# Rebalancing work between engines in the fused two-layer kernel: first group's head normalisation, the last expert sum, the order of one output matmul, and a two-bank MLP epilogue

A Trainium2 kernel in raw Bass, reviewed for correctness before it was run.

## The reference

~~~python
import numpy as np
import jax
import jax.numpy as jnp
def _softmax(x, axis=-1):
    return jax.nn.softmax(x, axis=axis)
def _gelu(x):
    return jax.nn.gelu(x, approximate=True)
def _silu(x):
    return jax.nn.silu(x)
def _sigmoid(x):
    return jax.nn.sigmoid(x)
def _layernorm(x, axis=-1, eps=1e-05):
    m = jnp.mean(x, axis=axis, keepdims=True)
    v = jnp.var(x, axis=axis, keepdims=True)
    return (x - m) / jnp.sqrt(v + eps)
def _scatter_add(tgt, idx, src, axis=0):
    return tgt.at[idx].add(src)
def _segment_sum(src, seg, n):
    return jax.ops.segment_sum(src, seg, n)
kernel_name = 'mk_xattn_ffn_d2_seqx_r8_e5055e'
def setup_inputs(seed: int=0):
    np.random.seed(seed)
    _w = jnp.asarray
    def _rec_inputs():
        import jax
        import jax.numpy as jnp
        _rk = jax.random.key(seed)
        x = -0.0005207 + 1.001 * jax.random.normal(jax.random.fold_in(_rk, 1), (32, 128, 128), jnp.float32)
        _lenS = 128 - jax.random.randint(jax.random.fold_in(_rk, 7), (32,), 0, max(1, 128 // 4) + 1, jnp.int32)
        _lenS2 = 128 - jax.random.randint(jax.random.fold_in(_rk, 8), (32,), 0, max(1, 128 // 4) + 1, jnp.int32)
        _ctx_1024P = jax.random.normal(jax.random.fold_in(_rk, 11), (32, 16, 128), jnp.float32)
        _ctx_1024c = jax.random.dirichlet(jax.random.fold_in(_rk, 511), 0.3 * jnp.ones((16,), jnp.float32), (32, 128))
        _ctx_1024t = jnp.einsum('bsk,bkd->bsd', _ctx_1024c, _ctx_1024P)
        _ctx_1024t = _ctx_1024t * jax.lax.rsqrt(jnp.mean(jnp.square(_ctx_1024t)) + 1e-12) * 0.953939
        ctx_1024 = -0.000514642 + 1.00011 * (_ctx_1024t + 0.3 * jax.random.normal(jax.random.fold_in(_rk, 611), (32, 128, 128), jnp.float32))
        return (x, ctx_1024)
    x, ctx_1024 = _rec_inputs()
    def _L0_xattn_setup():
        import jax, jax.numpy as jnp
        import numpy as np
        DIM = 128
        HEADS = 8
        HEAD_DIM = DIM // HEADS
        TAU = HEAD_DIM ** 0.5
        BS, SEQ = (1, 256)
        key = jax.random.key(seed)
        kq, kk, kv, kb = jax.random.split(key, 4)
        q = jax.random.normal(kq, (BS, SEQ, DIM), jnp.float32)
        k = jax.random.normal(kk, (BS, SEQ, DIM), jnp.float32)
        v = jax.random.normal(kv, (BS, SEQ, DIM), jnp.float32)
        Wi_w = jnp.zeros((HEADS, 3 * DIM), jnp.float32)
        Wi_b = 0.1 * jax.random.normal(kb, (HEADS,), jnp.float32)
        Wf_w = jnp.zeros((HEADS, 3 * DIM), jnp.float32)
        Wf_b = jnp.linspace(3.0, 6.0, HEADS, dtype=jnp.float32)
        gn_w = jnp.ones((DIM,), jnp.float32)
        gn_b = jnp.zeros((DIM,), jnp.float32)
        return {'q': q, 'k': k, 'v': v, 'Wi_w': Wi_w, 'Wi_b': Wi_b, 'Wf_w': Wf_w, 'Wf_b': Wf_b, 'gn_w': gn_w, 'gn_b': gn_b}
    _L0_xattn_all = _L0_xattn_setup()
    _L0_xattn_in = {k: v for k, v in _L0_xattn_all.items() if k in ('Wi_w', 'Wi_b', 'Wf_w', 'Wf_b', 'gn_w', 'gn_b')}
    del _L0_xattn_all
    def _L0_ffn_setup():
        import jax, jax.numpy as jnp
        import numpy as np
        NUM_EXPERTS = 8
        TOP_K = 2
        D_MODEL = 128
        D_FF = 512
        B, S = (2, 256)
        key = jax.random.key(seed)
        k1, k2, k3, k4 = jax.random.split(key, 4)
        scale_in = 1.0 / np.sqrt(D_MODEL)
        scale_ff = 1.0 / np.sqrt(D_FF)
        return {'hidden_states': jax.random.normal(k1, (B, S, D_MODEL), dtype=jnp.float32), 'gate_w': jax.random.normal(k2, (D_MODEL, NUM_EXPERTS), dtype=jnp.float32) * scale_in, 'w1': jax.random.normal(k3, (NUM_EXPERTS, D_MODEL, D_FF), dtype=jnp.float32) * scale_in, 'w2': jax.random.normal(k4, (NUM_EXPERTS, D_FF, D_MODEL), dtype=jnp.float32) * scale_ff}
    _L0_ffn_all = _L0_ffn_setup()
    _L0_ffn_in = {k: v for k, v in _L0_ffn_all.items() if k in ('gate_w', 'w1', 'w2')}
    del _L0_ffn_all
    def _L1_xattn_setup():
        import jax, jax.numpy as jnp
        import numpy as np
        HIDDEN = 128
        HEADS = 16
        HEAD_DIM = 64
        key = jax.random.key(seed)
        ks = jax.random.split(key, 7)
        B, Q, K = (2, 256, 512)
        s = 1.0 / np.sqrt(HIDDEN)
        return {'query': jax.random.normal(ks[0], (B, Q, HIDDEN), dtype=jnp.float32), 'key': jax.random.normal(ks[1], (B, K, HIDDEN), dtype=jnp.float32), 'value': jax.random.normal(ks[2], (B, K, HIDDEN), dtype=jnp.float32), 'w_q': jax.random.normal(ks[3], (HIDDEN, HEADS * HEAD_DIM), dtype=jnp.float32) * s, 'w_k': jax.random.normal(ks[4], (HIDDEN, HEADS * HEAD_DIM), dtype=jnp.float32) * s, 'w_v': jax.random.normal(ks[5], (HIDDEN, HEADS * HEAD_DIM), dtype=jnp.float32) * s, 'w_o': jax.random.normal(ks[6], (HEADS * HEAD_DIM, HIDDEN), dtype=jnp.float32) * s}
    _L1_xattn_all = _L1_xattn_setup()
    _L1_xattn_in = {k: v for k, v in _L1_xattn_all.items() if k in ('w_q', 'w_k', 'w_v', 'w_o')}
    del _L1_xattn_all
    def _L1_ffn_setup():
        import jax, jax.numpy as jnp
        import numpy as np
        D_MODEL = 128
        M = 64
        INNER = 16
        key = jax.random.key(seed)
        ks = jax.random.split(key, 9)
        def init(k, shape, fan_in):
            bound = 1.0 / np.sqrt(fan_in)
            return jax.random.uniform(k, shape, jnp.float32, -bound, bound)
        x = jax.random.normal(ks[0], (16, 512, D_MODEL), dtype=jnp.float32)
        Win = init(ks[1], (D_MODEL, M), D_MODEL)
        bin_ = init(ks[2], (M,), D_MODEL)
        W1 = init(ks[3], (M, INNER), 1)
        b1 = init(ks[4], (M, INNER), 1)
        W2 = init(ks[5], (M, INNER), INNER)
        b2 = init(ks[6], (M,), INNER)
        Wout = init(ks[7], (M, D_MODEL), M)
        bout = init(ks[8], (D_MODEL,), M)
        return {'x': x, 'Win': Win, 'bin_': bin_, 'W1': W1, 'b1': b1, 'W2': W2, 'b2': b2, 'Wout': Wout, 'bout': bout}
    _L1_ffn_all = _L1_ffn_setup()
    _L1_ffn_in = {k: v for k, v in _L1_ffn_all.items() if k in ('Win', 'bin_', 'W1', 'b1', 'W2', 'b2', 'Wout', 'bout')}
    del _L1_ffn_all
    return {'x': x, 'ctx_1024': ctx_1024, 'L0_xattn_Wi_w': _L0_xattn_in['Wi_w'], 'L0_xattn_Wi_b': _L0_xattn_in['Wi_b'], 'L0_xattn_Wf_w': _L0_xattn_in['Wf_w'], 'L0_xattn_Wf_b': _L0_xattn_in['Wf_b'], 'L0_xattn_gn_w': _L0_xattn_in['gn_w'], 'L0_xattn_gn_b': _L0_xattn_in['gn_b'], 'L0_ffn_gate_w': _L0_ffn_in['gate_w'], 'L0_ffn_w1': _L0_ffn_in['w1'], 'L0_ffn_w2': _L0_ffn_in['w2'], 'L1_xattn_w_q': _L1_xattn_in['w_q'], 'L1_xattn_w_k': _L1_xattn_in['w_k'], 'L1_xattn_w_v': _L1_xattn_in['w_v'], 'L1_xattn_w_o': _L1_xattn_in['w_o'], 'L1_ffn_Win': _L1_ffn_in['Win'], 'L1_ffn_bin_': _L1_ffn_in['bin_'], 'L1_ffn_W1': _L1_ffn_in['W1'], 'L1_ffn_b1': _L1_ffn_in['b1'], 'L1_ffn_W2': _L1_ffn_in['W2'], 'L1_ffn_b2': _L1_ffn_in['b2'], 'L1_ffn_Wout': _L1_ffn_in['Wout'], 'L1_ffn_bout': _L1_ffn_in['bout']}
def reference(x, ctx_1024, L0_xattn_Wi_w, L0_xattn_Wi_b, L0_xattn_Wf_w, L0_xattn_Wf_b, L0_xattn_gn_w, L0_xattn_gn_b, L0_ffn_gate_w, L0_ffn_w1, L0_ffn_w2, L1_xattn_w_q, L1_xattn_w_k, L1_xattn_w_v, L1_xattn_w_o, L1_ffn_Win, L1_ffn_bin_, L1_ffn_W1, L1_ffn_b1, L1_ffn_W2, L1_ffn_b2, L1_ffn_Wout, L1_ffn_bout):
    import jax
    import jax.numpy as jnp
    def _L0_xattn_ref(q, k, v, Wi_w, Wi_b, Wf_w, Wf_b, gn_w, gn_b):
        import jax, jax.numpy as jnp
        import numpy as np
        DIM = 128
        HEADS = 8
        HEAD_DIM = DIM // HEADS
        TAU = HEAD_DIM ** 0.5
        BS, SEQ = (1, 256)
        bs, seq, dim = q.shape
        gate_in = jnp.concatenate([q, k, v], axis=-1)
        itilde = jnp.einsum('bsd,hd->bhs', gate_in, Wi_w) + Wi_b[None, :, None]
        ftilde = jnp.einsum('bsd,hd->bhs', gate_in, Wf_w) + Wf_b[None, :, None]
        csum = jnp.cumsum(jax.nn.log_sigmoid(ftilde), axis=-1)
        Fmat = csum[..., :, None] - csum[..., None, :]
        mask = jnp.tril(jnp.ones((seq, seq), dtype=bool))
        F_act = jnp.where(mask, Fmat, -jnp.inf)
        Dtilde = F_act + itilde[..., None, :]
        max_d = jnp.max(Dtilde, axis=-1, keepdims=True)
        D = jnp.exp(Dtilde - max_d)
        qh = q.reshape(bs, seq, HEADS, HEAD_DIM).transpose(0, 2, 1, 3)
        kh = k.reshape(bs, seq, HEADS, HEAD_DIM).transpose(0, 2, 1, 3)
        vh = v.reshape(bs, seq, HEADS, HEAD_DIM).transpose(0, 2, 1, 3)
        Ctilde = jnp.einsum('bhid,bhjd->bhij', qh, kh) * D / TAU
        maxit = jnp.maximum(jnp.abs(jnp.sum(Ctilde, axis=-1, keepdims=True)), jnp.exp(-max_d))
        Htilde = jnp.einsum('bhij,bhjd->bhid', Ctilde, vh) / (maxit + 1e-06)
        x = Htilde.transpose(0, 2, 1, 3).reshape(bs * seq, HEADS, HEAD_DIM)
        mean = jnp.mean(x, axis=-1, keepdims=True)
        var = jnp.var(x, axis=-1, keepdims=True)
        xn = (x - mean) / jnp.sqrt(var + 1e-05)
        out = xn.reshape(bs * seq, DIM) * gn_w + gn_b
        return out.reshape(bs, seq, DIM)
    def _L0_ffn_ref(hidden_states, gate_w, w1, w2):
        import jax, jax.numpy as jnp
        import numpy as np
        NUM_EXPERTS = 8
        TOP_K = 2
        D_MODEL = 128
        D_FF = 512
        B, S = (2, 256)
        b, s, d = hidden_states.shape
        x = hidden_states.reshape(-1, d)
        gate_logits = x @ gate_w
        top_vals, top_idx = jax.lax.top_k(gate_logits, TOP_K)
        top_w = jax.nn.softmax(top_vals.astype(jnp.float32), axis=1).astype(x.dtype)
        combine = jnp.einsum('tke,tk->te', jax.nn.one_hot(top_idx, NUM_EXPERTS, dtype=x.dtype), top_w)
        h = jax.nn.relu(jnp.einsum('td,edf->etf', x, w1))
        expert_out = jnp.einsum('etf,efd->etd', h, w2)
        final = jnp.einsum('etd,te->td', expert_out, combine)
        return final.reshape(b, s, d)
    def _L1_xattn_ref(query, key, value, w_q, w_k, w_v, w_o):
        import jax, jax.numpy as jnp
        import numpy as np
        HIDDEN = 128
        HEADS = 16
        HEAD_DIM = 64
        B, Q, _ = query.shape
        Kl = key.shape[1]
        scale = HEAD_DIM ** (-0.5)
        q = (query @ w_q).reshape(B, Q, HEADS, HEAD_DIM).transpose(0, 2, 1, 3)
        k = (key @ w_k).reshape(B, Kl, HEADS, HEAD_DIM).transpose(0, 2, 1, 3)
        v = (value @ w_v).reshape(B, Kl, HEADS, HEAD_DIM).transpose(0, 2, 1, 3)
        scores = jnp.einsum('bhqd,bhkd->bhqk', q, k) * scale
        attn = jax.nn.softmax(scores, axis=-1)
        out = jnp.einsum('bhqk,bhkd->bhqd', attn, v)
        out = out.transpose(0, 2, 1, 3).reshape(B, Q, HEADS * HEAD_DIM)
        return out @ w_o
    def _L1_ffn_ref(x, Win, bin_, W1, b1, W2, b2, Wout, bout):
        import jax, jax.numpy as jnp
        import numpy as np
        D_MODEL = 128
        M = 64
        INNER = 16
        s = jnp.einsum('btd,dm->btm', x, Win) + bin_
        h = jax.nn.relu(s[..., None] * W1 + b1)
        g = jnp.einsum('btmh,mh->btm', h, W2) + b2
        out = jnp.einsum('btm,md->btd', g, Wout) + bout
        return out
    x = x + _L0_xattn_ref(_layernorm(x, axis=-1), ctx_1024, ctx_1024, L0_xattn_Wi_w, L0_xattn_Wi_b, L0_xattn_Wf_w, L0_xattn_Wf_b, L0_xattn_gn_w, L0_xattn_gn_b)
    x = x + _L0_ffn_ref(_layernorm(x, axis=-1), L0_ffn_gate_w, L0_ffn_w1, L0_ffn_w2)
    x = x + _L1_xattn_ref(_layernorm(x, axis=-1), ctx_1024, ctx_1024, L1_xattn_w_q, L1_xattn_w_k, L1_xattn_w_v, L1_xattn_w_o)
    x = x + _L1_ffn_ref(_layernorm(x, axis=-1), L1_ffn_Win, L1_ffn_bin_, L1_ffn_W1, L1_ffn_b1, L1_ffn_W2, L1_ffn_b2, L1_ffn_Wout, L1_ffn_bout)
    return x
_drawn_inputs = setup_inputs
def setup_inputs(seed=0):
    import zlib
    import numpy as np
    out = dict(_drawn_inputs(seed))
    spreads = {'L0_xattn_Wi_w': (0.0, 0.1),
     'L0_xattn_Wf_w': (0.0, 0.1),
     'L0_xattn_gn_w': (1.0, 0.2),
     'L0_xattn_gn_b': (0.0, 0.1)}
    factors = {'L0_xattn_Wi_b': 64.0, 'L1_ffn_bin_': 23.641}
    for name, (base, spread) in spreads.items():
        noise = np.random.default_rng([zlib.crc32(name.encode()), seed]).standard_normal(out[name].shape)
        drawn = base * np.exp(spread * noise) if base else spread * noise
        out[name] = jnp.asarray(drawn.astype(out[name].dtype))
    for name, factor in factors.items():
        out[name] = (out[name] * factor).astype(out[name].dtype)
    return out
~~~

## The kernel before

This version passed the check below.

Parts that the change does not touch are left out, as marked.

~~~python
from contextlib import ExitStack
import concourse.bass as bass
from concourse import mybir
F32 = mybir.dt.float32
F32R = mybir.dt.float32r
BF16 = mybir.dt.bfloat16
U32 = mybir.dt.uint32
ALU = mybir.AluOpType
ACT = mybir.ActivationFunctionType
AX = mybir.AxisListType.X
P = 128
G = 4
T = G * P
H0, D0 = 8, 16
E0, F0 = 8, 512
FC = F0 // P
NU = E0 * FC
H1, D1 = 16, 64
HQ = 4
NK = (H1 // HQ) * G
MI = 8
ROW2 = 32
BIG = 1e30
UNIT_AT = [16, 18, 20, 22, 24, 26, 28]
LAG = 3
HS_AT = {21: 0, 25: 1, 29: 2}
MLP_AT = 8
EPS = 1e-5
# ... lines 29 to 54 left out
def build(nc, x, ctx_in, Wi_w, Wi_b, Wf_w, Wf_b, gn_w, gn_b, gate_w, w1, w2, w_q, w_k, w_v, w_o,
          Win, bin_, W1, b1, W2, b2, Wout, bout, out):
    NG = x.shape[0] // G
# ... lines 58 to 60 left out
    with ExitStack() as es:
        def sb(name, shape, dt=F32):
            return es.enter_context(nc.sbuf_tensor(name, shape, dt))
        def sig(name, per):
            return Signal(es.enter_context(nc.semaphore(name)), per)
        bank = [es.enter_context(nc.psum_tensor(f"bank{i}", [P, T], F32)) for i in range(8)]
        UP = bank[0:3]
        YB = bank[3:5]
        TB = bank[5]
        XB = bank[6]
        HB = bank[7]
        PTB = [XB, UP[2]]
        KB = [[UP[1], UP[0], UP[2], UP[0]]] + [[UP[1], UP[0], TB, UP[2]]] * 3
# ... lines 74 to 145 left out
        gate_in = es.enter_context(nc.semaphore("gate_in"))
        affine_in = es.enter_context(nc.semaphore("affine_in"))
        set_pool = es.enter_context(nc.semaphore("set_pool"))
        blank = es.enter_context(nc.semaphore("blank"))
        stage_in = [es.enter_context(nc.semaphore(f"stage_in{i}")) for i in range(6)]
        stage_hi = es.enter_context(nc.semaphore("stage_hi"))
        stage_lo = es.enter_context(nc.semaphore("stage_lo"))
        qk_in = es.enter_context(nc.semaphore("qk_in"))
        vo_in = es.enter_context(nc.semaphore("vo_in"))
        gates_folded = es.enter_context(nc.semaphore("gates_folded"))
        fold_in = es.enter_context(nc.semaphore("fold_in"))
        set_pe = es.enter_context(nc.semaphore("set_pe"))
        set_act = es.enter_context(nc.semaphore("set_act"))
        set_dve = es.enter_context(nc.semaphore("set_dve"))
        ffn_in = es.enter_context(nc.semaphore("ffn_in"))
        ffn_fold = es.enter_context(nc.semaphore("ffn_fold"))
        ffn_pe = es.enter_context(nc.semaphore("ffn_pe"))
        zeroed = es.enter_context(nc.semaphore("zeroed"))
        x_in, c_in, ca_in = sig("x_in", 16), sig("c_in", 16), sig("ca_in", 16)
# ... lines 165 to 199 left out
        x3_ready, x3b_ready = sig("x3_ready", 1), sig("x3b_ready", 1)
        xh4_ready, xh4_turned, xh4T_ready = sig("xh4_ready", 1), sig("xh4_turned", 1), sig("xh4T_ready", 1)
        fu_done, fh_ready, fd_done = sig("fu_done", MI), sig("fh_ready", MI), sig("fd_done", MI)
        res_ready = sig("res_ready", 1)
        selw = ytmp[0:ROW2 * 2, :, :].rearrange("p a (h i) -> p (a h) i", i=P)
        w1row = x1[:, :, :].rearrange("p b d -> p (b d)"), x2[:, :, :].rearrange("p b d -> p (b d)")
        yrow = yacc[:, :, :].rearrange("p b d -> p (b d)")
        win_s, wout_s, b2_rep = yrow[:, 0:64], yrow[0:64, 64:192], yrow[0:64, 192:320]
        bout_row, b2_col = yrow[:, 320:448], yrow[0:64, 448:449]
        bin_c, w1_c, b1_c, w2_c = (sm[:, i, 0:MI] for i in range(4))
        wT = work[:, 2048:4096]
        proj_s = [work[:, 0:1024], work[:, 1024:2048], cb[:, :, :].rearrange("p n t -> p (n t)")]
        wo_s = [x3, xg]
        stage = [work[:, 4096:4608], work[:, 4608:5120], work[:, 5120:5632], ytmp[:, 0, :], ytmp[:, 1, :],
                 res[:, :, :].rearrange("p b d -> p (b d)")]
        n_turned = lambda w, half: (2, 4, 10)[w] + half
        n_joined = lambda w, q: (0, 6, 12)[w] + q
        n_low = lambda w, q: 4 * (w - 1) + q + 1
        def joined(t, q):
# ... lines 219 to 299 left out
        def _(pool):
# ... lines 301 to 312 left out
            gp.affine_select(out=causal[:], in_=causal[:], compare_op=ALU.is_ge, fill=-BIG, base=0,
                             pattern=[[1, P]], channel_multiplier=-1).then_inc(set_pool, 1)
            pool.wait_ge(set_pool, 3)
            gp.affine_select(out=selw, in_=selw, compare_op=ALU.not_equal, fill=1.0, base=-ROW2,
                             pattern=[[-1, 8], [0, P]], channel_multiplier=1)
# ... lines 318 to 323 left out
            gp.iota(expert_no[:], pattern=[[0, G], [1, E0]], base=0, channel_multiplier=0,
                    allow_small_or_imprecise_dtypes=True).then_inc(set_pool, 1)
            def rsqrt(i, g, var):
                n = var.shape[-1]
                r = rstd[i][:, 0:n]
                pool.wait_ge(ln_var[i].sem, ln_var[i].at(g))
                gp.tensor_tensor(r, var, eps_col[:, 0:n], ALU.add).then_inc(pool_ln[i].sem, 1)
                pool.wait_ge(pool_ln[i].sem, pool_ln[i].at(g))
                gp.tensor_tensor(r, r, neg_half[:, 0:n], ALU.pow).then_inc(ln_rstd[i].sem, 1)
            def masked_queries(g, b):
                if b == 0:
                    pool.wait_ge(xhT_ready.sem, xhT_ready.at(g))
                if b >= 2:
                    pool.wait_ge(s_done.sem, s_done.at(g, 2 * (b - 2) + 2))
                else:
                    pool.wait_ge(s_done.sem, s_done.at(g.shift(-1)))
                gp.tensor_tensor(qm[:, b % 2], xhT[:, b, :].unsqueeze(1).to_broadcast([P, H0, P]),
                                 headmask[:, :].unsqueeze(2).to_broadcast([P, H0, P]),
                                 ALU.mult).then_inc(qm_ready.sem, 1)
            def head_rstd(g, part):
                if part == 0:
                    pool.wait_ge(ln_var[4].sem, ln_var[4].at(g))
                    gp.tensor_tensor(rstd[4][:], sm[:, 5, :], eps_col[:], ALU.add).then_inc(pool_ln[4].sem, 1)
                    pool.wait_ge(pool_ln[4].sem, pool_ln[4].at(g))
                r = rstd[4][:, 8 * part:8 * part + 8]
                gp.tensor_tensor(r, r, neg_half[:, 0:8], ALU.pow).then_inc(ln_rstd[4].sem, 1)
            hb = hn[:].rearrange("p (b h) d -> p b (h d)", b=G)
            row = lambda t: t[:, :].unsqueeze(1).to_broadcast([P, G, P])
            def affine(g):
                pool.wait_ge(hn_scaled.sem, hn_scaled.at(g))
                gp.tensor_tensor(hb, hb, row(gnw), ALU.mult).then_inc(pool_gn.sem, 1)
                pool.wait_ge(pool_gn.sem, pool_gn.at(g, 1))
                gp.tensor_tensor(hb, hb, row(gnb), ALU.add).then_inc(pool_gn.sem, 1)
            def residual0(g):
                pool.wait_ge(pool_gn.sem, pool_gn.at(g, 2))
                pool.wait_ge(x2_ready.sem, x2_ready.at(g.shift(-1)))
                gp.tensor_tensor(x1[:], hb, x0[:], ALU.add).then_inc(x1_ready.sem, 1)
            def expert_sum(g, e):
                pool.wait_ge(ymul.sem, ymul.at(g, e + 1))
                if e >= 2:
                    pool.wait_ge(yadd.sem, yadd.at(g, e - 1))
                gp.tensor_tensor(yacc[:, :, :].rearrange("p b d -> p (b d)"),
                                 yacc[:, :, :].rearrange("p b d -> p (b d)"), ytmp[:, e % 2, :],
                                 ALU.add).then_inc(yadd.sem, 1)
            def experts(g, more):
                n = g.shift(1)
                if more:
                    rsqrt(0, n, mv[0][:, :, 1])
                    masked_queries(n, 0)
                expert_sum(g, 1)
                if more:
                    masked_queries(n, 1)
                for e in range(2, E0):
                    expert_sum(g, e)
                    if more and e in (3, 4):
                        masked_queries(n, e - 1)
            def attention(g, more):
                n = g.shift(1)
                rsqrt(2, g, mv[2][:, :, 1])
                for k in range(NK):
                    pool.wait_ge(r_ready.sem, r_ready.at(g, k + 1))
                    gp.tensor_tensor(pr[:, k % 3], pr[:, k % 3],
                                     pm[:, k % 3, 2, :].unsqueeze(2).to_broadcast([P, HQ, P]),
                                     ALU.mult).then_inc(p_ready.sem, 1)
                    if more:
                        if k in (4, 5):
# ... lines 390 to 397 left out
                rsqrt(3, g, mv[3][:, :, 1])
                pool.wait_ge(x3_ready.sem, x3_ready.at(g))
                pool.wait_ge(stored.sem, stored.at(g.shift(-1)))
                gp.tensor_tensor(x3b[:], x3[:], f_last[:, :].unsqueeze(1).to_broadcast([P, G, P]),
                                 ALU.add).then_inc(x3b_ready.sem, 1)
            def body(g, more, prev):
                experts(g, more)
                attention(g, more)
            def prologue():
                g = Group(0)
                rsqrt(0, g, mv[0][:, :, 1])
                pool.wait_ge(set_pe, n_joined(2, 3))
                for b in range(G):
                    masked_queries(g, b)
                for part in range(4):
                    head_rstd(g, part)
                affine(g)
                residual0(g)
                rsqrt(1, g, mv[1][:, :, 1])
            run(body, prologue, lambda g: None, pool)
        @block.scalar
        def _(act):
            sc = nc.scalar
            act.preload_act_table_set("natural_log_exp_and_others")
            def turned_weights(w, half):
                act.wait_ge(set_pe, n_turned(w, half))
                dst = wT[:, 1024 * (w % 2) + 512 * half:1024 * (w % 2) + 512 * half + 512]
                sc.activation(dst, UP[half][:, :], ACT.Copy).then_inc(set_act, 1)
            def joined_high(w, q):
                act.wait_ge(set_pe, n_joined(w, q))
# ... lines 428 to 433 left out
            def queries(g):
                act.wait_ge(xh1_turned.sem, xh1_turned.at(g))
                act.wait_ge(s_done.sem, s_done.at(g.shift(-1)))
                sc.activation(flat(xhT), TB[:, :], ACT.Copy).then_inc(xhT_ready.sem, 1)
            def contexts(g):
                act.wait_ge(c_turned.sem, c_turned.at(g))
                act.wait_ge(h_done.sem, h_done.at(g.shift(-1)))
                sc.activation(flat(cT), TB[:, :], ACT.Copy).then_inc(cT_ready.sem, 1)
                sc.activation(caug[:, :, :, 0:D0], c0[:, :, :].rearrange("p b (h d) -> p b h d", h=H0),
                              ACT.Copy).then_inc(caug_ready.sem, 1)
            def gates(g):
                act.wait_ge(gates_done.sem, gates_done.at(g))
                act.wait_ge(dve_rows.sem, dve_rows.at(g.shift(-1)))
                sc.activation(frow[:], TB[ROW2:ROW2 + H0, :], ACT.Identity,
                              bias=gbias[ROW2:ROW2 + H0, :]).then_inc(act_gates.sem, 1)
# ... lines 449 to 456 left out
            def columns(g):
                act.wait_ge(acat_turned.sem, acat_turned.at(g))
                act.wait_ge(x1_ready.sem, x1_ready.at(g.shift(-1)))
                tb = TB[:, :].rearrange("p (b r) -> p b r", b=G)
                sc.activation(acol[:], tb[:, :, 0:H0], ACT.Copy)
# ... lines 462 to 465 left out
            def head_outputs(g, b):
                act.wait_ge(h_done.sem, h_done.at(g, 2 * b + 2))
                sc.activation(hs[:, H0 * b:H0 * b + H0, :].rearrange("p h d -> p (h d)"),
                              HB[:, 0:H0 * (D0 + 1)], ACT.Copy).then_inc(hs_ready.sem, 1)
            def tokens2(g):
                act.wait_ge(xh2_turned.sem, xh2_turned.at(g))
                sc.activation(flat(xh2T), TB[:, :], ACT.Copy).then_inc(xh2T_ready.sem, 1)
            def logits(g):
                act.wait_ge(logits_done.sem, logits_done.at(g))
                sc.activation(logit[:].rearrange("p b e -> p (b e)"), TB[:, 0:G * E0], ACT.Copy).then_inc(logits_read.sem, 1)
            def top_weight(g):
                act.wait_ge(top_diff.sem, top_diff.at(g))
                sc.activation(pe12[:, 1, :], pe12[:, 0, :], ACT.Exp).then_inc(top_exp.sem, 1)
            def tokens4(g):
                act.wait_ge(xh4_turned.sem, xh4_turned.at(g))
                sc.activation(xh4T, TB[:, :], ACT.Copy).then_inc(xh4T_ready.sem, 1)
            def mlp_inner(g, c):
                act.wait_ge(fu_done.sem, fu_done.at(g, c + 1))
                if c >= 2:
                    act.wait_ge(fd_done.sem, fd_done.at(g, c - 1))
                sc.activation(fh[:, c % 2, :], XB[:, :], ACT.Relu,
                              bias=f_bias[:, c:c + 1]).then_inc(fh_ready.sem, 1)
            def inner_high(g, u):
                act.wait_ge(up_done.sem, up_done.at(g, u + 1))
                if u >= 4:
                    act.wait_ge(down_done.sem, down_done.at(g, u - 3))
                sc.activation(uh[:, u % 4, :], UP[u % 3][:, :], ACT.Relu).then_inc(hh_ready.sem, 1)
            def experts(g, more, prev):
                n, p = g.shift(1), g.shift(-1)
                for u in range(NU):
# ... lines 496 to 498 left out
                    if u % FC == 1:
                        act.wait_ge(cb_done.sem, cb_done.at(g, e + 1))
                        if e >= 2:
                            act.wait_ge(ymul.sem, ymul.at(g, e - 1))
                        else:
                            act.wait_ge(ymul.sem, ymul.at(g.shift(-1)))
                        sc.activation(cb[:, e % 2, :], TB[:, :], ACT.Copy).then_inc(cb_ready.sem, 1)
                    if prev:
# ... lines 507 to 525 left out
                    if u == 30:
                        act.wait_ge(ca_turned.sem, ca_turned.at(g))
                        sc.activation(flat(cTh), TB[:, :], ACT.Copy).then_inc(cth_ready.sem, 1)
            def attention(g, more):
                n = g.shift(1)
# ... lines 531 to 609 left out
                    if k >= 2 and k % 2 == 0:
                        head_outputs(g, k // 2 - 1)
                tokens2(g)
                logits(g)
                top_weight(g)
                inner_high(g, 0)
            def epilogue(g):
                tokens4(g)
                for c in range(MI):
                    mlp_inner(g, c)
            run(body, prologue, epilogue, act)
        @block.vector
        def _(dve):
            v = nc.vector
            ln_chain = [Chain(s, dve) for s in dve_ln]
            rows, gn, tp = Chain(dve_rows, dve), Chain(dve_gn, dve), Chain(dve_top, dve)
            def joined_low(w, q):
                dve.wait_ge(set_act, n_joined(w, q))
                hi, lo = (wqk_h, wqk_l) if w == 1 else (wvo_h, wvo_l)
                v.scalar_tensor_tensor(joined(lo, q), YB[q % 2][:, :].rearrange("p (i d) -> p i d", i=4),
                                       D1 ** -0.5 if w == 1 else 1.0, joined(hi, q),
                                       ALU.mult, ALU.subtract).then_inc(set_dve, 1)
            def expert_low(e):
                dve.wait_ge(stage_hi, e + 1)
                v.tensor_tensor(expert_part(e, w1l, w2l), stage[e % 6], expert_part(e, w1h, w2h),
                                ALU.subtract).then_inc(stage_lo, 1)
            def fold_mlp():
                dve.wait_ge(ffn_in, 16 * 25)
                v.tensor_copy(b2_rep, b2_col.to_broadcast([64, P])).then_inc(ffn_fold, 1)
                v.tensor_tensor(bin_c, bin_c, w1_c, ALU.mult).then_inc(ffn_fold, 1)
                for n in range(2):
                    v.tensor_tensor(f_in[:, 512 * n:512 * n + 512].rearrange("p (m i) -> p m i", i=16),
                                    win_s[:, 32 * n:32 * n + 32].unsqueeze(2).to_broadcast([P, 32, 16]),
                                    w1row[n].rearrange("p (m i) -> p m i", i=16), ALU.mult)
                v.tensor_tensor(f_out[:], f_out[:], w2_c.unsqueeze(2).to_broadcast([P, MI, P]), ALU.mult)
                dve.wait_ge(ffn_fold, 2)
                v.tensor_tensor(f_bias[:], bin_c, b1_c, ALU.add).then_inc(ffn_fold, 1)
            flat = lambda t: t[:].rearrange("p b d -> p (b d)")
            def moments(i, g, src):
# ... lines 649 to 657 left out
            def normalise(i, g, src, dst, ready):
                dve.wait_ge(ln_rstd[i].sem, ln_rstd[i].at(g))
                for b in range(G):
                    last = v.tensor_scalar(dst[:, b, :], src[:, b, :], mv[i][:, b, 0:1],
# ... lines 662 to 669 left out
            def gate_rows(g, part):
# ... lines 671 to 680 left out
                else:
                    dve.wait_ge(d_done.sem, d_done.at(g.shift(-1)))
                    mh = flat(mhl)
                    rows.link(v.tensor_scalar(mh[0:H0, :], trow[:], -1.0, None, ALU.mult))
                    rows.link(v.scalar_tensor_tensor(mh[ROW2:ROW2 + H0, :], trow[:], -1.0, mh[0:H0, :],
                                                     ALU.mult, ALU.subtract))
                    rows.end()
            def decay(g, k, bank=XB):
                b, hf = k // 2, k % 2
                if k == 0:
# ... lines 691 to 693 left out
                v.tensor_tensor(ex[:, k % 2], bank[:, :].rearrange("p (h i) -> p h i", h=4),
                                acol[:, b, 4 * hf:4 * hf + 4].unsqueeze(2).to_broadcast([P, 4, P]),
                                ALU.add).then_inc(e_added.sem, 1)
            def weigh(g, k, bank=XB):
                dve.wait_ge(s_done.sem, s_done.at(g, k + 1))
                dve.wait_ge(e_exp.sem, e_exp.at(g, k + 1))
                v.tensor_tensor(ex[:, k % 2], bank[:, :].rearrange("p (h i) -> p h i", h=4),
                                ex[:, k % 2], ALU.mult).then_inc(c_done.sem, 1)
            def head_norm(g, part):
                R = G * H0
# ... lines 704 to 714 left out
                    gn.link(v.scalar_tensor_tensor(hn[:], wide(sm[:, 3, :]), -1.0 / D0, hn[:], ALU.mult, ALU.add))
                elif part == 2:
                    gn.link(v.tensor_tensor(hq[:], hn[:], hn[:], ALU.mult))
                    gn.link(v.reduce_sum(sm[:, 4, :], hq[:], AX))
                    v.tensor_scalar(sm[:, 5, :], sm[:, 4, :], 1.0 / D0, None, ALU.mult).then_inc(ln_var[4].sem, 1)
                    gn.end()
                else:
                    dve.wait_ge(ln_rstd[4].sem, ln_rstd[4].at(g))
                    v.tensor_tensor(hn[:], hn[:], wide(rstd[4][:, :]), ALU.mult).then_inc(hn_scaled.sem, 1)
            def moments1(g):
                dve.wait_ge(x1_ready.sem, x1_ready.at(g))
                moments(1, g, x1)
            def normalise1(g):
                dve.wait_ge(xh1_turned.sem, xh1_turned.at(g))
                normalise(1, g, x1, xh, xh2_ready)
            def split_tokens(g):
                dve.wait_ge(xh2T_ready.sem, xh2T_ready.at(g))
                dve.wait_ge(up_done.sem, up_done.at(g.shift(-1)))
                v.tensor_copy(x2h[:], flat(xh2T)).then_inc(dve_split.sem, 1)
                dve.wait_ge(dve_split.sem, dve_split.at(g))
                v.tensor_tensor(x2l[:], flat(xh2T), x2h[:], ALU.subtract).then_inc(x2hl_ready.sem, 1)
            def choose(g, part):
                wide2 = lambda ap: ap.unsqueeze(2).to_broadcast([P, G, E0])
# ... lines 738 to 752 left out
                else:
# ... lines 754 to 759 left out
                    tp.end()
                    dve.wait_ge(comb_turned.sem, comb_turned.at(g.shift(-1)))
                    v.tensor_tensor(comb[:, 2], comb[:, 0], comb[:, 1], ALU.add).then_inc(comb_ready.sem, 1)
            def expert_rows(g):
                dve.wait_ge(comb_turned.sem, comb_turned.at(g))
                dve.wait_ge(cb_done.sem, cb_done.at(g.shift(-1)))
                v.tensor_copy(chl[0:E0, :], TB[0:E0, :]).then_inc(dve_chl.sem, 1)
                dve.wait_ge(dve_chl.sem, dve_chl.at(g))
                v.tensor_tensor(chl[ROW2:ROW2 + E0, :], TB[0:E0, :], chl[0:E0, :],
# ... lines 769 to 781 left out
            def experts(g, more, prev):
                n, p = g.shift(1), g.shift(-1)
                def scale_out(e):
                    dve.wait_ge(down_done.sem, down_done.at(g, FC * e + FC))
                    dve.wait_ge(cb_ready.sem, cb_ready.at(g, e + 1))
                    if e == 0:
                        dve.wait_ge(y_turned.sem, y_turned.at(g.shift(-1)))
                        dst = flat(yacc)
                    else:
                        if e >= 3:
                            dve.wait_ge(yadd.sem, yadd.at(g, e - 2))
                        else:
                            dve.wait_ge(yadd.sem, yadd.at(g.shift(-1)))
                        dst = ytmp[:, e % 2, :]
                    v.tensor_tensor(dst, YB[e % 2][:, :], cb[:, e % 2, :], ALU.mult).then_inc(ymul.sem, 1)
                for u in range(NU):
                    dve.wait_ge(hh_ready.sem, hh_ready.at(g, u + 1))
# ... lines 799 to 815 left out
                            gate_rows(n, u - 12)
                        if u - 1 in UNIT_AT:
                            weigh(n, UNIT_AT.index(u - 1))
                        if u in UNIT_AT:
                            decay(n, UNIT_AT.index(u))
                    if u == 30:
                        dve.wait_ge(cth_ready.sem, cth_ready.at(g))
                        v.tensor_tensor(flat(cTl), TB[:, :], flat(cTh), ALU.subtract).then_inc(ctl_ready.sem, 1)
                scale_out(E0 - 1)
            def attention(g, more):
                n = g.shift(1)
                def key_side(h):
                    dve.wait_ge(uh_ready.sem, uh_ready.at(g, h + 1))
                    v.tensor_tensor(ul[:, h % HQ, :], KB[h // HQ][h % HQ][:, :], uh[:, h % HQ, :],
                                    ALU.subtract).then_inc(ul_ready.sem, 1)
                def row_max(k):
                    s = YB[k % 2][:, :].rearrange("p (h j) -> p h j", h=HQ)
                    dve.wait_ge(a_done.sem, a_done.at(g, k + 1))
                    if k >= 3:
                        dve.wait_ge(p_exp.sem, p_exp.at(g, k - 2))
                    v.reduce_max(pm[:, k % 3, 0, :], s, AX, negate=True).then_inc(a_max.sem, 1)
                def values(k):
                    dve.wait_ge(v_done.sem, v_done.at(g, k + 1))
                    dve.wait_ge(pv_done.sem, pv_done.at(g, k - 1))
                    v.tensor_copy(vv[:, k % 2].rearrange("p h i -> p (h i)"), UP[1][:, :]).then_inc(v_ready.sem, 1)
                def row_scale(k):
                    dve.wait_ge(p_exp.sem, p_exp.at(g, k + 1))
# ... lines 843 to 847 left out
                dve.wait_ge(y_turned.sem, y_turned.at(g))
                v.tensor_tensor(flat(x2), TB[:, :], flat(x1), ALU.add).then_inc(x2_ready.sem, 1)
                dve.wait_ge(x2_ready.sem, x2_ready.at(g))
                moments(2, g, x2)
                key_side(2)
                key_side(3)
                dve.wait_ge(xh4_turned.sem, xh4_turned.at(g.shift(-1)))
                normalise(2, g, x2, xg, xh3_ready)
                dve.wait_ge(x3h_ready.sem, x3h_ready.at(g))
                v.tensor_tensor(flat(x3l), TB[:, :], flat(x3h), ALU.subtract).then_inc(x3l_ready.sem, 1)
                for k in range(NK + 1):
                    next_q = k % HQ == HQ - 1 and k < NK - 1
# ... lines 860 to 890 left out
            def prologue():
# ... lines 892 to 904 left out
                dve.wait_ge(gate_in, 16 * 4)
                v.tensor_tensor(wg[:, P:2 * P], wg[:, P:2 * P], wg[:, 2 * P:3 * P], ALU.add).then_inc(gates_folded, 1)
                dve.wait_ge(set_pool, 4)
                v.tensor_copy(ident_bf[:], ident[:])
# ... lines 909 to 915 left out
                for q in range(4):
                    joined_low(2, q)
                    expert_low(4 + q)
                decay(g, 0, XB)
                for k in range(2 * G):
                    if k + 1 < 2 * G:
                        decay(g, k + 1, (XB, YB[0])[(k + 1) % 2])
                    weigh(g, k, (UP[0], UP[1])[k % 2])
                    expert_low(8 + k)
                fold_mlp()
                dve.wait_ge(affine_in, 16 * 3)
                dve.wait_ge(ffn_fold, 3)
                for part in range(3):
                    head_norm(g, part)
                dve.wait_ge(ffn_pe, 1)
                v.tensor_tensor(f_last[:], UP[2][:, 0:P], bout_row, ALU.add).then_inc(ffn_fold, 1)
                head_norm(g, 3)
                moments1(g)
                normalise1(g)
                split_tokens(g)
                choose(g, 0)
                choose(g, 1)
                expert_rows(g)
            def epilogue(g):
                moments3(g)
                normalise3(g)
# ... lines 942 to 944 left out
        def _(pe):
# ... lines 946 to 995 left out
            def decay(g, k, bank=XB):
# ... lines 997 to 1004 left out
                last.then_inc(d_done.sem, 1)
            def scores0(g, k, bank=XB):
                b, hf = k // 2, k % 2
                pe.wait_ge(qm_ready.sem, qm_ready.at(g, b + 1))
                pe.matmul(bank[:, :], cT[:, b, :], qm[:, b % 2, 4 * hf:4 * hf + 4, :].rearrange("p h i -> p (h i)"),
                          start=True, stop=True).then_inc(s_done.sem, 1)
            def decay_after(g, k):
                pe.wait_ge(c_done.sem, c_done.at(g, k))
                decay(g, k)
            def scores_after(g, k):
                pe.wait_ge(e_added.sem, e_added.at(g, k + 1))
                scores0(g, k)
            def outputs(g, k):
                b, hf = k // 2, k % 2
                pe.wait_ge(c_done.sem, c_done.at(g, k + 1))
# ... lines 1020 to 1029 left out
                for b in range(G):
                    last = pe.matmul(TB[:, E0 * b:E0 * b + E0], xh2T[:, b, :], wgate[:], start=True, stop=True)
                last.then_inc(logits_done.sem, 1)
            def turn_choice(g):
                pe.wait_ge(logits_read.sem, logits_read.at(g))
                pe.wait_ge(comb_ready.sem, comb_ready.at(g))
                for b in range(G):
                    last = pe.transpose(TB[0:E0, P * b:P * b + P], comb[:, 2, b, :], ident[:])
                last.then_inc(comb_turned.sem, 1)
            def inner(g, c):
                if c == 0:
                    pe.wait_ge(xh4T_ready.sem, xh4T_ready.at(g))
                if c:
                    pe.wait_ge(fh_ready.sem, fh_ready.at(g, c))
                pe.matmul(XB[:, :], f_in[:, P * c:P * c + P], xh4T, start=True,
                          stop=True).then_inc(fu_done.sem, 1)
            def outer(g, c):
                pe.wait_ge(fh_ready.sem, fh_ready.at(g, c + 1))
                for b in range(G):
                    last = pe.matmul(HB[:, P * b:P * b + P], fh[:, c % 2, P * b:P * b + P], f_out[:, c, :],
                                     start=(c == 0 and b == 0), stop=(c == MI - 1), skip_group_check=True)
                last.then_inc(fd_done.sem, 1)
            def up(g, u):
                e, c = u // FC, u % FC
# ... lines 1054 to 1056 left out
                split(UP[u % 3][:, :], w1h[:, e, cols], w1l[:, e, cols], x2h[:], x2l[:],
                      True, True).then_inc(up_done.sem, 1)
            def experts(g, more, prev):
                n, p = g.shift(1), g.shift(-1)
                def spread(e):
# ... lines 1062 to 1070 left out
                    elif more and e == 4:
                        pe.wait_ge(acol_ready.sem, acol_ready.at(n))
                    pe.matmul(TB[:, :], sel[:, e, :], chl[:, :], start=True, stop=True).then_inc(cb_done.sem, 1)
                def down(u):
                    e, c = u // FC, u % FC
                    pe.wait_ge(hl_ready.sem, hl_ready.at(g, u + 1))
                    if c == 0 and e >= 2:
                        pe.wait_ge(ymul.sem, ymul.at(g, e - 1))
                    split(YB[e % 2][:, :], w2h[:, u, :], w2l[:, u, :], uh[:, u % 4, :], ul[:, u % 4, :],
                          c == 0, c == FC - 1).then_inc(down_done.sem, 1)
# ... lines 1081 to 1128 left out
            def attention(g, more, prev):
# ... lines 1130 to 1142 left out
                def scores(k):
# ... lines 1144 to 1153 left out
                    split(YB[k % 2][:, :].rearrange("p (h j) -> p h j", h=HQ), x3h[:, b, :], x3l[:, b, :],
                          uh[:, :, cols], ul[:, :, cols], True, True).then_inc(a_done.sem, 1)
                def values(k):
                    q, b = k // G, k % G
# ... lines 1158 to 1164 left out
                    split(UP[1][:, :].rearrange("p (h j) -> p h j", h=HQ), cTh[:, b, :], cTl[:, b, :],
                          wvo_h[:, cols, :], wvo_l[:, cols, :], True, True).then_inc(v_done.sem, 1)
                def turn_probs(k):
                    pe.wait_ge(p_ready.sem, p_ready.at(g, k + 1))
# ... lines 1169 to 1175 left out
                def weighted(k):
# ... lines 1177 to 1179 left out
                    elif k == 0 and prev:
                        pe.wait_ge(res_ready.sem, res_ready.at(g.shift(-1)))
                    pe.wait_ge(pts_ready.sem, pts_ready.at(g, k + 1))
                    pe.wait_ge(v_ready.sem, v_ready.at(g, k + 1))
                    for i in range(HQ):
                        last = pe.matmul(HB[:, P * b:P * b + P], pts[:, k % 2, i, :], vv[:, k % 2, i, :],
                                         start=(k == 0 and i == 0), stop=(q == 3 and i == HQ - 1),
                                         skip_group_check=True)
                    last.then_inc(pv_done.sem, 1)
                key_side(0)
                key_side(1)
                if more:
                    decay_after(n, 7)
                    outputs(n, 6)
                pe.wait_ge(yadd.sem, yadd.at(g))
                turn(yacc, y_turned)
                key_side(2)
                key_side(3)
                values(0)
                if more:
                    scores_after(n, 7)
                values(1)
                pe.wait_ge(x2_ready.sem, x2_ready.at(g))
                pe.wait_ge(xh3_ready.sem, xh3_ready.at(g))
                turn(xg, xh3_turned)
                for k in range(NK + LAG):
                    next_q = k % HQ == HQ - 1 and k < NK - 1
                    if k >= LAG:
                        turn_probs(k - LAG)
                    if k < NK:
                        scores(k)
                    if next_q:
                        for h in range(k + 1, k + 1 + HQ):
                            key_side(h)
                    if 2 <= k - 1 < NK:
# ... lines 1215 to 1240 left out
            def prologue():
# ... lines 1242 to 1265 left out
                for k in range(2 * G + 1):
# ... lines 1267 to 1273 left out
                    if k >= 1:
                        outputs(g, k - 1)
                pe.wait_ge(ffn_fold, 1)
                pe.matmul(UP[2][:, 0:P], b2_rep, wout_s, start=True, stop=True).then_inc(ffn_pe, 1)
                pe.wait_ge(xh2_ready.sem, xh2_ready.at(g))
                turn(xh, xh2_turned)
                logits(g)
                pe.wait_ge(x2hl_ready.sem, x2hl_ready.at(g))
                for u in range(3):
                    up(g, u)
                turn_choice(g)
            def epilogue(g):
                pe.wait_ge(xh4_ready.sem, xh4_ready.at(g))
                turn(xg, xh4_turned)
                for c in range(MI + 1):
                    if c < MI:
                        inner(g, c)
                    if c >= 1:
                        outer(g, c - 1)
            run(body, prologue, epilogue, pe)
_INS = ['x', 'ctx_1024', 'L0_xattn_Wi_w', 'L0_xattn_Wi_b', 'L0_xattn_Wf_w', 'L0_xattn_Wf_b', 'L0_xattn_gn_w',
        'L0_xattn_gn_b', 'L0_ffn_gate_w', 'L0_ffn_w1', 'L0_ffn_w2', 'L1_xattn_w_q', 'L1_xattn_w_k',
        'L1_xattn_w_v', 'L1_xattn_w_o', 'L1_ffn_Win', 'L1_ffn_bin_', 'L1_ffn_W1', 'L1_ffn_b1', 'L1_ffn_W2',
        'L1_ffn_b2', 'L1_ffn_Wout', 'L1_ffn_bout']
def kernel(**inputs):
    import numpy as _np
# ... lines 1300 to 1304 left out
    for name in _INS:
        a = _np.ascontiguousarray(inputs[name])
        arrays[f"in_{name}_dram"] = a
        args.append(nc.dram_tensor(f"in_{name}_dram", a.shape, _mybir.dt.from_np(a.dtype), kind="ExternalInput").ap())
    shape = arrays["in_x_dram"].shape
    args.append(nc.dram_tensor("out_0_dram", shape, _mybir.dt.float32, kind="ExternalOutput").ap())
# ... lines 1311 to 1314 left out
~~~

## The change

The change shortens waits at the start, at the end and between the two halves of each group. In the prologue the Vector engine finishes group 0's head normalisation, affine and residual per sequence itself, as soon as each slice of `rstd[4]` is ready, and the MLP fold moves behind the head statistics with its columns staged in `logit` instead of `sm`. In every group the Vector engine takes over the last expert addition from the Pool engine, and the tensor engine issues `outputs(n, 6)` later. The epilogue MLP alternates between `XB` and `UP[0]`, so one inner matmul can run while the previous one is being activated.

~~~diff
--- before.py
+++ after.py
@@ -151,8 +151,9 @@
         stage_hi = es.enter_context(nc.semaphore("stage_hi"))
         stage_lo = es.enter_context(nc.semaphore("stage_lo"))
         qk_in = es.enter_context(nc.semaphore("qk_in"))
         vo_in = es.enter_context(nc.semaphore("vo_in"))
+        dve_first = es.enter_context(nc.semaphore("dve_first"))
         gates_folded = es.enter_context(nc.semaphore("gates_folded"))
         fold_in = es.enter_context(nc.semaphore("fold_in"))
         set_pe = es.enter_context(nc.semaphore("set_pe"))
         set_act = es.enter_context(nc.semaphore("set_act"))
@@ -205,9 +206,9 @@
         w1row = x1[:, :, :].rearrange("p b d -> p (b d)"), x2[:, :, :].rearrange("p b d -> p (b d)")
         yrow = yacc[:, :, :].rearrange("p b d -> p (b d)")
         win_s, wout_s, b2_rep = yrow[:, 0:64], yrow[0:64, 64:192], yrow[0:64, 192:320]
         bout_row, b2_col = yrow[:, 320:448], yrow[0:64, 448:449]
-        bin_c, w1_c, b1_c, w2_c = (sm[:, i, 0:MI] for i in range(4))
+        bin_c, w1_c, b1_c, w2_c = (logit[:, i, :] for i in range(4))
         wT = work[:, 2048:4096]
         proj_s = [work[:, 0:1024], work[:, 1024:2048], cb[:, :, :].rearrange("p n t -> p (n t)")]
         wo_s = [x3, xg]
         stage = [work[:, 4096:4608], work[:, 4608:5120], work[:, 5120:5632], ytmp[:, 0, :], ytmp[:, 1, :],
@@ -349,14 +350,14 @@
                 gp.tensor_tensor(r, r, neg_half[:, 0:8], ALU.pow).then_inc(ln_rstd[4].sem, 1)
             hb = hn[:].rearrange("p (b h) d -> p b (h d)", b=G)
             row = lambda t: t[:, :].unsqueeze(1).to_broadcast([P, G, P])
             def affine(g):
-                pool.wait_ge(hn_scaled.sem, hn_scaled.at(g))
+                pool.wait_ge(hn_scaled.sem, hn_scaled.at(g.shift(-1)))
                 gp.tensor_tensor(hb, hb, row(gnw), ALU.mult).then_inc(pool_gn.sem, 1)
-                pool.wait_ge(pool_gn.sem, pool_gn.at(g, 1))
+                pool.wait_ge(pool_gn.sem, pool_gn.at(g.shift(-1), 1))
                 gp.tensor_tensor(hb, hb, row(gnb), ALU.add).then_inc(pool_gn.sem, 1)
             def residual0(g):
-                pool.wait_ge(pool_gn.sem, pool_gn.at(g, 2))
+                pool.wait_ge(pool_gn.sem, pool_gn.at(g.shift(-1), 2))
                 pool.wait_ge(x2_ready.sem, x2_ready.at(g.shift(-1)))
                 gp.tensor_tensor(x1[:], hb, x0[:], ALU.add).then_inc(x1_ready.sem, 1)
             def expert_sum(g, e):
                 pool.wait_ge(ymul.sem, ymul.at(g, e + 1))
@@ -372,9 +373,9 @@
                     masked_queries(n, 0)
                 expert_sum(g, 1)
                 if more:
                     masked_queries(n, 1)
-                for e in range(2, E0):
+                for e in range(2, E0 - 1):
                     expert_sum(g, e)
                     if more and e in (3, 4):
                         masked_queries(n, e - 1)
             def attention(g, more):
@@ -410,10 +411,8 @@
                 for b in range(G):
                     masked_queries(g, b)
                 for part in range(4):
                     head_rstd(g, part)
-                affine(g)
-                residual0(g)
                 rsqrt(1, g, mv[1][:, :, 1])
             run(body, prologue, lambda g: None, pool)
         @block.scalar
         def _(act):
@@ -478,13 +477,13 @@
                 sc.activation(pe12[:, 1, :], pe12[:, 0, :], ACT.Exp).then_inc(top_exp.sem, 1)
             def tokens4(g):
                 act.wait_ge(xh4_turned.sem, xh4_turned.at(g))
                 sc.activation(xh4T, TB[:, :], ACT.Copy).then_inc(xh4T_ready.sem, 1)
-            def mlp_inner(g, c):
+            def mlp_inner(g, c, bank=XB):
                 act.wait_ge(fu_done.sem, fu_done.at(g, c + 1))
                 if c >= 2:
                     act.wait_ge(fd_done.sem, fd_done.at(g, c - 1))
-                sc.activation(fh[:, c % 2, :], XB[:, :], ACT.Relu,
+                sc.activation(fh[:, c % 2, :], bank[:, :], ACT.Relu,
                               bias=f_bias[:, c:c + 1]).then_inc(fh_ready.sem, 1)
             def inner_high(g, u):
                 act.wait_ge(up_done.sem, up_done.at(g, u + 1))
                 if u >= 4:
@@ -615,9 +614,9 @@
                 inner_high(g, 0)
             def epilogue(g):
                 tokens4(g)
                 for c in range(MI):
-                    mlp_inner(g, c)
+                    mlp_inner(g, c, (XB, UP[0])[c % 2])
             run(body, prologue, epilogue, act)
         @block.vector
         def _(dve):
             v = nc.vector
@@ -720,8 +719,21 @@
                     gn.end()
                 else:
                     dve.wait_ge(ln_rstd[4].sem, ln_rstd[4].at(g))
                     v.tensor_tensor(hn[:], hn[:], wide(rstd[4][:, :]), ALU.mult).then_inc(hn_scaled.sem, 1)
+            def finish_heads(g, b):
+                seq, rows8 = hn[:, H0 * b:H0 * b + H0, :], hn[:, H0 * b:H0 * b + H0, :].rearrange("p h d -> p (h d)")
+                dve.wait_ge(ln_rstd[4].sem, ln_rstd[4].at(g, b + 1))
+                v.tensor_tensor(seq, seq, rstd[4][:, H0 * b:H0 * b + H0].unsqueeze(2).to_broadcast([P, H0, D0]),
+                                ALU.mult).then_inc(dve_first, 1)
+                dve.wait_ge(dve_first, 3 * b + 1)
+                v.tensor_tensor(rows8, rows8, gnw[:, :], ALU.mult).then_inc(dve_first, 1)
+                dve.wait_ge(dve_first, 3 * b + 2)
+                v.tensor_tensor(rows8, rows8, gnb[:, :], ALU.add).then_inc(dve_first, 1)
+                dve.wait_ge(dve_first, 3 * b + 3)
+                last = v.tensor_tensor(x1[:, b, :], rows8, x0[:, b, :], ALU.add)
+                if b == G - 1:
+                    last.then_inc(x1_ready.sem, 1)
             def moments1(g):
                 dve.wait_ge(x1_ready.sem, x1_ready.at(g))
                 moments(1, g, x1)
             def normalise1(g):
@@ -821,8 +833,11 @@
                     if u == 30:
                         dve.wait_ge(cth_ready.sem, cth_ready.at(g))
                         v.tensor_tensor(flat(cTl), TB[:, :], flat(cTh), ALU.subtract).then_inc(ctl_ready.sem, 1)
                 scale_out(E0 - 1)
+                dve.wait_ge(ymul.sem, ymul.at(g))
+                dve.wait_ge(yadd.sem, yadd.at(g, E0 - 2))
+                v.tensor_tensor(flat(yacc), flat(yacc), ytmp[:, (E0 - 1) % 2, :], ALU.add).then_inc(yadd.sem, 1)
             def attention(g, more):
                 n = g.shift(1)
                 def key_side(h):
                     dve.wait_ge(uh_ready.sem, uh_ready.at(g, h + 1))
@@ -921,16 +936,16 @@
                     if k + 1 < 2 * G:
                         decay(g, k + 1, (XB, YB[0])[(k + 1) % 2])
                     weigh(g, k, (UP[0], UP[1])[k % 2])
                     expert_low(8 + k)
-                fold_mlp()
-                dve.wait_ge(affine_in, 16 * 3)
-                dve.wait_ge(ffn_fold, 3)
                 for part in range(3):
                     head_norm(g, part)
+                fold_mlp()
                 dve.wait_ge(ffn_pe, 1)
                 v.tensor_tensor(f_last[:], UP[2][:, 0:P], bout_row, ALU.add).then_inc(ffn_fold, 1)
-                head_norm(g, 3)
+                dve.wait_ge(affine_in, 16 * 3)
+                for b in range(G):
+                    finish_heads(g, b)
                 moments1(g)
                 normalise1(g)
                 split_tokens(g)
                 choose(g, 0)
@@ -1035,14 +1050,14 @@
                 pe.wait_ge(comb_ready.sem, comb_ready.at(g))
                 for b in range(G):
                     last = pe.transpose(TB[0:E0, P * b:P * b + P], comb[:, 2, b, :], ident[:])
                 last.then_inc(comb_turned.sem, 1)
-            def inner(g, c):
+            def inner(g, c, bank=XB, alone=True):
                 if c == 0:
                     pe.wait_ge(xh4T_ready.sem, xh4T_ready.at(g))
-                if c:
+                elif alone:
                     pe.wait_ge(fh_ready.sem, fh_ready.at(g, c))
-                pe.matmul(XB[:, :], f_in[:, P * c:P * c + P], xh4T, start=True,
+                pe.matmul(bank[:, :], f_in[:, P * c:P * c + P], xh4T, start=True,
                           stop=True).then_inc(fu_done.sem, 1)
             def outer(g, c):
                 pe.wait_ge(fh_ready.sem, fh_ready.at(g, c + 1))
                 for b in range(G):
@@ -1189,9 +1204,8 @@
                 key_side(0)
                 key_side(1)
                 if more:
                     decay_after(n, 7)
-                    outputs(n, 6)
                 pe.wait_ge(yadd.sem, yadd.at(g))
                 turn(yacc, y_turned)
                 key_side(2)
                 key_side(3)
@@ -1201,8 +1215,10 @@
                 values(1)
                 pe.wait_ge(x2_ready.sem, x2_ready.at(g))
                 pe.wait_ge(xh3_ready.sem, xh3_ready.at(g))
                 turn(xg, xh3_turned)
+                if more:
+                    outputs(n, 6)
                 for k in range(NK + LAG):
                     next_q = k % HQ == HQ - 1 and k < NK - 1
                     if k >= LAG:
                         turn_probs(k - LAG)
@@ -1286,9 +1302,11 @@
                 pe.wait_ge(xh4_ready.sem, xh4_ready.at(g))
                 turn(xg, xh4_turned)
                 for c in range(MI + 1):
                     if c < MI:
-                        inner(g, c)
+                        if c >= 2:
+                            pe.wait_ge(fh_ready.sem, fh_ready.at(g, c - 1))
+                        inner(g, c, (XB, UP[0])[c % 2], alone=False)
                     if c >= 1:
                         outer(g, c - 1)
             run(body, prologue, epilogue, pe)
 _INS = ['x', 'ctx_1024', 'L0_xattn_Wi_w', 'L0_xattn_Wi_b', 'L0_xattn_Wf_w', 'L0_xattn_Wf_b', 'L0_xattn_gn_w',
~~~

## The check

The check is the build for the chip, then a run in the instruction-level simulator with its race detector on. The run must end, and the outputs must be finite and agree with the reference within bounds. The ways it can end:

A. it passes
B. a data race: two accesses to the same memory (SBUF, PSUM or DRAM) that nothing orders, a PSUM bank conflict among them
C. a semaphore race: a wait that different increments can meet, or an increment or clear that is not ordered with a wait and can change what the wait sees
D. deadlock or hang: instructions wait on each other for ever, whether the build finds the cycle, the simulator stops, or the run times out
E. NaN or inf turns up in an output or on the way
F. wrong values: finite, but they differ from the reference by more than the check allows
G. a read of memory that was never written or still holds another tile's data, or an access out of bounds
H. the build refuses the kernel: no space, an operand or instruction that the hardware rules do not allow, or a check of the builder such as low-precision accumulation
I. the chip stops the program with an error

## The review, before the run

**Counters that skip group 0.** `hn_scaled` and `pool_gn` no longer count in the prologue.
- For group n ≥ 1, `hn_scaled` reaches n, and `hn_scaled.at(g.shift(-1))` asks for n.
- `pool_gn` advances by two per group. For n = 1 the waits are 1 and 2, which match its own increments.
- `x1_ready` still counts group 0, now from Vector. Pool's next increment waits for `x2_ready.at(g.shift(-1))`, which follows Vector's wait on `x1_ready`. The two producers are therefore ordered.
- The remaining doubt is an elided wait on `pool_gn` or `hn_scaled` by another engine. Nothing shown needs one, because Vector's `moments1` already waits for `x1_ready` before `hn` is reused.

**`yadd` with two producers.** Pool contributes e = 1..6, so six increments, and Vector adds the seventh.
- Vector first waits for `yadd.at(g, E0 - 2)`, which is 6, and for `ymul.at(g)`, which covers its own write of `ytmp[:, 1]`.
- PE's `yadd.at(g)` still means 7(g+1).
- Pool's next increment needs `ymul.at(n, 2)`. Vector only raises that after `scale_out(1)` waits for `yadd.at(g.shift(-1))`, so the increments cannot cross.
- Pool reaches e = 6 without needing anything from Vector's attention phase. `masked_queries(n, 3)` needs `s_done` 4, which is produced inside the expert loop. No cycle is found.

**`finish_heads`.**
- `ln_rstd[4]` gets one increment per part, and b+1 matches part b's eight columns.
- `dve_first` gains three per b, with waits 3b+1 to 3b+3, and ends at 12.
- Each read-after-write on `hn` is waited for. The DVE skill page says program order alone would not make these safe.
- `affine_in` is waited for before `gnw` and `gnb` are read.
- `x1` also holds `w1row[0]`. Its last reader is `fold_mlp` on the same engine, and the `dve_first` waits complete after it.
- Pool's next write of `rstd[4]` needs group 1's `ln_var[4]`, which comes after Vector's group 0 reads.

**Fold columns in `logit`.**
- The old place, `sm`, would now collide with `head_norm`, which runs first. `logit` is [P, 4, 8], so `logit[:, i, :]` gives four [P, 8] columns, the same shape as before.
- ACT overwrites `logit` after `logits_done`, which depends on `xh2_ready`, raised by Vector after the fold.
- Dropping the wait for `ffn_fold` 3 is safe because `head_norm`, which overwrote the columns in `sm` behind it, now runs before the fold, and the columns lie in `logit`; `f_last` does not read `f_bias`. PE's `ffn_fold` 1 still comes from `b2_rep`.
- `head_norm` before the fold cannot block. PE finishes all eight outputs before its `ffn_fold` wait.

**`outputs(n, 6)` moved.**
- It writes `HB`. The matmuls it now follows write `TB`, `UP` and `XB`, so no bank is disturbed.
- `ex[:, 0]` stays live; unit 7 uses `ex[:, 1]`.
- A deadlock would need something before `xh3_ready` to wait for `h_done` 7. ACT waits only for even counts.
- `decay(7)` cannot need `h_done` 7. The prologue issues `decay(g, k + 1, …)` before `weigh(g, k, …)`, so that wait would already have hung there.

**Epilogue banks.**
- `inner(c)` for c ≥ 2 waits for `fh_ready.at(g, c - 1)`, so activations 0..c-2 have left that bank.
- `inner(1)` writes `UP[0]` without its own wait. Its last readers, the key-side copies, finish before `xh4_ready`.
- ACT uses the same `(XB, UP[0])[c % 2]`. `fh` reuse is still guarded by `fd_done.at(g, c - 1)`.
- `HB` accumulation still starts once, at c = 0 and b = 0. The in-loop calls keep `XB` and `alone=True`.

**Numerics.** The same fp32 operations are done on another engine, in the same order for the expert sum.

**Least trusted place.** The group-0 offset of `hn_scaled` and `pool_gn`, together with the shared producers of `x1_ready` and `yadd`, because some consumers are elided.

A 86%, B 4%, C 3%, D 4%, E 0.5%, F 1.5%, G 0.5%, H 0.4%, I 0.1%.

Forecast: A.

## The result

The version passed the check.

## Which parts matter

Each of these was run through the same check:

- the change without its part at lines 353 to 415 (from `pool.wait_ge(hn_scaled.sem, hn_scaled.at(g))`) of the kernel before: deadlocked ("DeadlockException: Deadlock detected! / simulate(): machine quiescent with 51 timeline(s) still parked — deadlock: /   core 0 I-2133: parked on SemWait { wait: SyncWait { sync_type: semaphore, id: 134, ant_name: Some("ln_rstd1"), wait_mode: sem_ge_imm, wait_value: Some(1), wait_reg: None }, receive_overhead_ns: 7 }")

## Why

It holds because the waits moved together with the work on both engines. The run with one part left out shows this for Pool's prologue. That part also holds the shifted waits and the shorter `expert_sum` range, which the run does not separate; the other places rest on the full pass and on the printed lines.

**Pool prologue and Vector head work.** Without the part at lines 353 to 415, Pool again calls `affine(g)` and `residual0(g)` in its prologue, before `rsqrt(1, g, mv[1][:, :, 1])`. `affine` then waits for `hn_scaled.at(g)`, which is 1 for group 0.

Vector no longer calls `head_norm(g, 3)` in its prologue, and that branch holds the printed `hn_scaled` increment. In code order Vector runs `finish_heads`, `moments1`, then `normalise1`, whose `normalise` waits for `ln_rstd[i].at(g)`. A later `head_norm` part 3 stands behind that wait.

So Vector waits for Pool's `rsqrt(1)`. Pool stands before it, at a signal that Vector raises only later. The tool shows the first half: a wait parked on `ln_rstd1` with `wait_value: Some(1)`. That the parked engine is Vector, and Pool's place at `hn_scaled`, are read from the code; the message prints neither.

In the full version both calls are gone from Pool's prologue, so `rsqrt(1)` comes straight after `head_rstd` and waits for `ln_var[1]`, not for `hn_scaled`.

**Later groups.** Group 0 adds nothing to `hn_scaled` or `pool_gn` now. Group 1 raises them to 1 and 2, and `g.shift(-1)` asks for just those values. Keeping `pool_gn.at(g, 1)` would ask for 3 after one increment, and Pool would park. That slip alone was not run.

**Expert sum.** `range(2, E0 - 1)` with `expert_sum(g, 1)` gives six Pool increments. Vector waits for `yadd.at(g, E0 - 2)`, the sixth, and for `ymul.at(g)`, then adds the seventh. PE's `yadd.at(g)` keeps its meaning. Pool's first addition of the next group needs `ymul.at(g, 2)`. Vector raises that after its own wait for `yadd.at(g.shift(-1))`, so the two producers stay ordered. Without the wait for six, Vector could add into `yacc` while Pool was still adding (not run).

**Staging columns.** `head_norm` now runs before `fold_mlp` and uses `sm[:, 3, :]` to `sm[:, 5, :]`. The old `w2_c` lay in `sm[:, 3, 0:MI]`. Moving the columns to `logit` removes that overlap. ACT first writes `logit` after `logits_done`, which stands behind `xh2_ready` on PE. Vector raises `xh2_ready` after the fold.

**`finish_heads`.** Each dependent step waits for `dve_first` at 3b+1, 3b+2 and 3b+3, and the count ends at 12. `ln_rstd[4].at(g, b + 1)` matches Pool's four parts of eight columns.

**Epilogue.** `inner(c)` reuses the bank of `inner(c-2)`. `fh_ready.at(g, c - 1)` says that activation c-2 is done. The earlier `outer(c-2)` already waits for the same count, so the new explicit wait repeats it. PE and ACT both pick `(XB, UP[0])[c % 2]`. Alternating on one side only would make ACT read a bank that PE did not fill for odd c (not run).

**`outputs(n, 6)`.** It moves behind matmuls into other banks and stays ahead of the loop over `NK + LAG`. The calls of `weighted`, which starts `HB` afresh, are in lines left out.

**Not settled.** No run isolates the `logit` move, the `yadd` handover, the `outputs` move or the epilogue. Further consumers of `h_done`, `hn_scaled` and `pool_gn` may stand in lines left out, and there only the pass speaks.

## On a chip

The epilogue now has PE filling one PSUM bank while ACT reads the other. The Trainium skill's page "PSUM — Partial Sum Buffer" says that two engines in one bank and quadrant at once raise an error on silicon, and the code keeps them apart by `fu_done` and `fh_ready`, untried on a chip here. Whether the rebalancing saves time there rests on nothing shown.

## The review in hindsight

The forecast was right. The step that decided it was counting `hn_scaled` and `pool_gn` from group 1 and matching both `yadd` producers with numbers; the review also named that group-0 offset as the least trusted place, and the run with a part left out deadlocked in group 0, over `hn_scaled` as far as the code shows.

One gap is real. The review checked the waits of groups n ≥ 1 but never traced Pool's prologue in code order. There `affine` stood before `rsqrt(1)`, so keeping the two calls with their old waits would stop Vector's `normalise1`. "Nothing shown needs one" speaks of waits by other engines, and nothing printed contradicts it.

A smaller point: the epilogue step is right that the wait for `fh_ready.at(g, c - 1)` covers the bank, but it does not say that `outer(c-2)` already waits for the same count.

## What to carry to other kernels

When work moves from one engine to another, look for the signal that the old path raised and for every wait that still expects it in that trip. A wait left behind also holds up all later work on its in-order engine, so the deadlock can be reported at another signal, as `ln_rstd1` was here. Where the first group stops counting, recompute each later wait value with real numbers.
